# A change to a kernel

A Trainium2 kernel in raw Bass. Each change is traced through the code before it is run; then its result is given, and at the end why.

## The inputs

From the reference program:

~~~python
kernel_name = 'mk_audio_tower_d1_tok_audfeat512_r4_8d91f5'
~~~

The reference program's inputs, by name, type and shape:

~~~text
x: float32 [64, 196, 96]
L0_tok_kv_w: float32 [1152, 96]
L0_tok_kv_g: float32 [1152]
L0_tok_kv_b: float32 [1152]
L0_tok_kv_m: float32 [1152]
L0_tok_kv_v: float32 [1152]
L0_tok_q_w: float32 [384, 96]
L0_tok_q_g: float32 [384]
L0_tok_q_b: float32 [384]
L0_tok_q_m: float32 [384]
L0_tok_q_v: float32 [384]
L0_tok_proj_w: float32 [128, 768]
L0_tok_proj_g: float32 [128]
L0_tok_proj_b: float32 [128]
L0_tok_proj_m: float32 [128]
L0_tok_proj_v: float32 [128]
L0_tok_attention_biases: float32 [12, 196]
L0_tok_bias_idxs: int32 [49, 196]
L0_attn_W_Q: float32 [128, 128]
L0_attn_W_K: float32 [128, 128]
L0_attn_W_V: float32 [128, 128]
L0_attn_W_G: float32 [128, 128]
L0_attn_W_O: float32 [128, 128]
L0_attn_gn_weight: float32 [128]
L0_attn_gn_bias: float32 [128]
L0_ffn_gate_w: float32 [128, 16]
L0_ffn_w1: float32 [16, 128, 512]
L0_ffn_b1: float32 [16, 512]
L0_ffn_w2: float32 [16, 512, 128]
L0_ffn_b2: float32 [16, 128]
L0_ffn_sw1: float32 [128, 512]
L0_ffn_sb1: float32 [512]
L0_ffn_sw2: float32 [512, 128]
L0_ffn_sb2: float32 [128]
~~~

## The kernel

This version passes the check below. Parts that the changes do not touch are left out, as marked.

~~~python
import math
from contextlib import ExitStack
import numpy as np
import concourse.bass as bass
from concourse import mybir
F32 = mybir.dt.float32
BF16 = mybir.dt.bfloat16
I32 = mybir.dt.int32
ALU = mybir.AluOpType
ACT = mybir.ActivationFunctionType
AX = mybir.AxisListType
ds = bass.ds
B, RES, STRIDE = 64, 14, 2
N = RES * RES
NQ = (RES // STRIDE) ** 2
C = 96
CA = C + 1
H, KD, VD = 12, 32, 64
DH = H * VD
NOFF = N
HALF = N // 2
ROWS = H * NQ
CH = 5
CR = -(-ROWS // CH)
D = 128
T2 = 2 * NQ
NP = B // 2
T = B * NQ
# ... lines 29 to 35 left out
HC = HID // 128
CAP = T // E
TH = CAP // 2
EC = 8
ROW = D + E
SA, SB_ = -(-CAP // 16), 16
SLOTS = SA * SB_
RING = 4
EG = 8
def chunk_rows(c):
    return min(CR, ROWS - c * CR)
def build(nc, d, out):
    with ExitStack() as ctx:
        tok_scope = ExitStack()
        scope = [ctx]
        def sb(name, shape, dt=F32):
            return scope[0].enter_context(nc.sbuf_tensor(name, shape, dt))
        def sem(name):
            return ctx.enter_context(nc.semaphore(name))
        psum = ctx.enter_context(nc.psum_tensor("psum", [128, 8, 512], F32))
        bank = [psum[:, k, :] for k in range(8)]
# ... lines 57 to 63 stand in the diff
        head_mask = sb("head_mask", [D, RH])
        decay = sb("decay", [T2, RH, T2])
        gn_w, gn_b = sb("gn_w", [T2, D]), sb("gn_b", [T2, D])
        gate_w = sb("gate_w", [D, E])
        sw1, sw2 = sb("sw1", [D, HID]), sb("sw2", [128, HC, D])
        sb1, sb2 = sb("sb1", [128, HC]), sb("sb2", [T2, D])
        same_expert = sb("same_expert", [128, 128])
        before = sb("before", [128, 128])
        iota_slot = sb("iota_slot", [T2, SB_])
        tok_col = sb("tok_col", [T2, 1])
        tile_num = sb("tile_num", [T2, TG, EC])
# ... lines 75 to 81 stand in the diff
        par_qk = sb("par_qk", [KD, 4, 2 * H])
        s_qk = sb("s_qk", [KD, 2, 2 * H])
        q_aug = sb("q_aug", [KD, H, CA])
        k_aug = sb("k_aug", [KD, H, CA])
        qk_mat = sb("qk_mat", [CA, H, CA])
        NV = (DH + D) // 128
        par_v = sb("par_v", [128, 4, NV])
        s_v = sb("s_v", [128, 2, NV])
        s_diag = sb("s_diag", [128, 2, NV, 128])
        ones = sb("ones", [128, 128])
        proj_shift = sb("proj_shift", [T2, D])
        v_w = sb("v_w", [C, DH])
        v_aug = sb("v_aug", [CA, H, VD + 1])
        proj = sb("proj", [128, DH // 128, D])
        idx_i = sb("idx_i", [7, 7 * N], I32)
        idx_bf = sb("idx_bf", [7, 7 * N], BF16)
# ... lines 98 to 107 stand in the diff
        probs = sb("probs", [CR, 2, CH, N])
        neg_max = sb("neg_max", [CR, 2, CH])
        p_t = sb("p_t", [HALF, 2, ROWS])
        px_t = sb("px_t", [CA, H, T2])
        o_rec = sb("o_rec", [T2, 2, H // 2])
        o_sb = sb("o_sb", [T2, DH])
        o_u = sb("o_u", [T2, DH])
        o_a = sb("o_a", [T2, DH])
        three = sb("three", [T2, 1])
        a_t = sb("a_t", [128, DH // 128, T2])
        tok_scope.close()
        scope[0] = ctx
        hn_t = sb("hn_t", [D, T])
        hn_g = [sb(f"hn_g{p}", [D, GT]) for p in range(2)]
        rows = sb("rows", [T2, NP, ROW])
        logit = sb("logit", [T2, NP, E])
        lmax, lsum = sb("lmax", [T2, NP]), sb("lsum", [T2, NP])
        stats = sb("stats", [T2, TG, 6])
        mean_var = sb("mean_var", [T2, TG, 2])
        rstd = sb("rstd", [T2, TG])
        ln = sb("ln", [T2, TG, D])
# ... lines 129 to 181 left out
        small_in, wts2_in = sem("small_in"), sem("wts2_in")
# ... lines 183 to 189 left out
        (step, ln_step, gn_step, stat_step, var_ready, std_ready, ln_ready, lt_ready, lt_copied, q_ready, k_ready, k_copied, vg_ready, vg_copied, qm_made,
         sa_ready, sb_ready, sb_copied, sa_done, sb_done, pv_ready, ret_copied, c_ready, sq_ready, gvar_ready, gstd_ready, gn_ready,
         pool_step, z_done, zs_ready, zt_ready, zt_copied, wo_ready, h2_done, stats_done, sb2_added, l_var, l_std, hn_ready, hnt_ready, hnt_copied, hng_copied,
         rows_copied, lg_ready, lg_done, lx_ready, le_ready, pr_ready, xp_ready, xp_copied, sh_ready, sh_gelu, shy_ready, shy_taken, out_ready,
         cnt_ready, tot_ready, col_ready, off_ready, slot_ready, slot_taken, hot_ready, made_a, made_b, slots_split, place_ready, tile_even, tile_odd, list_ready, list_done, lr_ready, lr_done,
         table_out, list_out, list_in, idx_copied, tt_ready, tt_copied, eh_ready, eh_gelu, ey_ready, ey_taken, y_done,
         scattered) = (sem(n) for n in names)
        out_sent = [sem(f"out_sent{p}") for p in range(2)]
        tok_in = [sem(f"tok_in{p}") for p in range(RING)]
        ew_in = [sem(f"ew_in{p}") for p in range(RING)]
        out_rows = out.rearrange("(i p) c -> p i c", p=T2)
        const_in = sem("const_in")
        wts_in = sem("wts_in")
        bias_back = sem("bias_back")
        bias_stored = [sem(f"bias_stored{p}") for p in range(2)]
        ones_set, ones_made = sem("ones_set"), sem("ones_made")
        idx_spread, scale_ready, scale_used = sem("idx_spread"), sem("scale_ready"), sem("scale_used")
        x_in = [sem(f"x_in{p}") for p in range(2)]
        set_dve = sem("set_dve")
        set_act = sem("set_act")
        bank_read, parts_done = sem("bank_read"), sem("parts_done")
# ... lines 211 to 216 stand in the diff
        s_ready, s_taken = sem("s_ready"), sem("s_taken")
        ttr_done, exp_done = sem("ttr_done"), sem("exp_done")
        t_ready, pt_copied = sem("t_ready"), sem("pt_copied")
        px_ready, px_copied = sem("px_ready"), sem("px_copied")
        o_ready, o_read, o_rec_done = sem("o_ready"), sem("o_read"), sem("o_rec_done")
        u_ready, a_ready = sem("u_ready"), sem("a_ready")
        at_ready, at_copied = sem("at_ready"), sem("at_copied")
        h_ready, h_copied = sem("h_ready"), sem("h_copied")
        dve_waited, pool_waited = sem("dve_waited"), sem("pool_waited")
        idx_flat = d["idx"].rearrange("q k -> (q k)")
        W7 = 7 * N
        def row_of_h(g):
            return h_all[:, g, :]
        with nc.Block() as block:
            @block.sync
            def _(sp):
                sp.dma_start(iota_off[:], d["iota_off"]).then_inc(const_in, 16)
                sp.dma_start(bias_cols[:], d["bias_cols"]).then_inc(const_in, 16)
                sp.dma_start(ident[:], d["ident"]).then_inc(const_in, 16)
                sp.dma_start(idx_i[:], idx_flat.rearrange("(k n) -> k n", k=7)).then_inc(const_in, 16)
                sp.dma_start(par_qk[:], d["par_qk"]).then_inc(wts_in, 16)
                sp.dma_start(par_v[:], d["par_v"]).then_inc(wts_in, 16)
                sp.dma_start(q_w[:], d["q_w"]).then_inc(wts_in, 16)
                sp.dma_start(k_w[:], d["k_w"]).then_inc(wts_in, 16)
                sp.dma_start(v_w[:], d["v_w"]).then_inc(wts_in, 16)
                sp.dma_start(proj[:], d["proj"]).then_inc(wts_in, 16)
                def load_x(i, p):
                    sp.dma_start(x_t[p][0:C, :], d["x_t"][:, ds(i * 2 * N, 2 * N)]).then_inc(x_in[p], 16)
                    sp.dma_start(x_n[p][:, :, 0:C],
                                 d["x"][ds(i * 2, 2)].rearrange("b (s p) c -> p (b s) c", s=2)).then_inc(x_in[p], 16)
                load_x(0, 0)
# ... lines 248 to 262 stand in the diff
                    sp.dma_start(o[:], d[n]).then_inc(wts2_in, 16)
                for o, n in ((gn_w, "gn_w"), (gn_b, "gn_b"), (sb2, "sb2")):
                    sp.dma_start(o[:], d[n].partition_broadcast(T2)).then_inc(wts2_in, 16)
                with sp.Fori(1, NP // 2) as j:
                    for p in range(2):
                        sp.wait_ge(o_ready, 2 * (2 * j + p) - 2)
                        load_x(2 * j + p, p)
                sp.wait_ge(h_copied, NP)
                sp.wait_ge(rows_copied, NG)
                sp.wait_ge(pr_ready, 1)
                sp.dma_start(prob_rows.rearrange("(i p) c -> p i c", p=T2), rows[:, :, :]).then_inc(table_out, 16)
                def load_expert(e, p):
                    sp.dma_start(w1[p][:], d["w1"][ds(e, 1)].rearrange("e d h -> (e d) h")).then_inc(ew_in[p], 16)
                    sp.dma_start(w2[p][:], d["w2"][ds(e, 1)].rearrange("e k c n -> (e k) c n")).then_inc(ew_in[p], 16)
                    sp.dma_start(b1[p][:], d["b1"][ds(e, 1)].rearrange("e k c -> (e k) c")).then_inc(ew_in[p], 16)
                    sp.dma_start(b2[p][:], d["b2"][ds(e, 1)].rearrange("e n -> (e n)").partition_broadcast(TH)).then_inc(ew_in[p], 16)
                for e in range(RING):
                    load_expert(e, e)
                with sp.Fori(0, NG // 2) as j:
                    for p in range(2):
                        sp.wait_ge(out_ready, 2 * j + p + 1)
# ... lines 284 to 295 left out
            def _(pool):
# ... lines 297 to 303 left out
                nc.gpsimd.memset(ones[:], 1.0).then_inc(ones_made, 1)
# ... lines 305 to 315 left out
                def gate_input(g):
# ... lines 317 to 319 left out
                    nc.gpsimd.tensor_tensor(ret_n[:], ret_n[:], gn_b[:].unsqueeze(1).to_broadcast([T2, TG, D]), ALU.add).then_inc(pool_step, 1)
                    pool.wait_ge(pool_step, 2 * g + 2)
                    zg = gate_all[:, ds(TG * g, TG), :]
                    nc.gpsimd.tensor_tensor(zg, ret_n[:], zg, ALU.add).then_inc(z_done, 1)
# ... lines 324 to 338 left out
                nc.gpsimd.tensor_tensor(h_all[:], h_all[:], sb2[:].unsqueeze(1).to_broadcast([T2, NP, D]), ALU.add).then_inc(sb2_added, 1)
                def add_residual(g, p):
                    pool.wait_ge(shy_taken, g + 1)
                    nc.gpsimd.tensor_tensor(out_g[p][:], out_g[p][:], h_all[:, ds(TG * g, TG), :], ALU.add).then_inc(out_ready, 1)
# ... lines 343 to 361 left out
                    if not (isinstance(e, int) and e == 0):
                        pool.wait_ge(scattered, 32 * e)
                def scatter(e, p):
                    pool.wait_ge(y_done, 2 * e + 2)
                    pool.sem_inc(pool_waited, 1)
                    for s in range(2):
                        nc.gpsimd.indirect_dma_start(out=out, out_offset=bass.IndirectOffsetOnAxis(ap=idx_to[p][:, s:s + 1], axis=0),
                                                     in_=y[p][s][:], in_offset=None, compute_op=ALU.add).then_inc(scattered, 16)
                def step_expert(e, p):
                    gather((p - 1) % RING)
                    before_scattered(e)
                    scatter(e, p)
                for e in range(RING):
                    step_expert(e, e)
                with pool.Fori(1, E // RING - 1) as j:
                    for p in range(RING):
                        step_expert(RING * j + p, p)
                step_expert(E - RING, 0)
                for p in range(1, RING):
                    before_scattered(E - RING + p)
# ... lines 382 to 396 stand in the diff
                        nc.scalar.activation(s_qk[:, 0, :], s_qk[:, 0, :], ACT.Sqrt).then_inc(set_act, 1)
                def exps(k, kp):
                    for c in range(CH):
                        m = chunk_rows(c)
                        act.wait_ge(ttr_done, CH * k + c + 1)
                        nc.scalar.activation(probs[0:m, kp, c, :], probs[0:m, kp, c, :], ACT.Exp,
                                             bias=neg_max[0:m, kp, c:c + 1], scale=-1.0).then_inc(exp_done, 1)
                def copy_px(k, b, banks):
                    for a in range(2):
                        act.wait_ge(px_ready, 2 * k + a + 1)
                        nc.scalar.copy(px_t[:, a * 6:(a + 1) * 6, b * NQ:(b + 1) * NQ],
                                       m_bank[banks[a]][0:CA, 0:6 * NQ].rearrange("p (h q) -> p h q", h=6)).then_inc(px_copied, 1)
                def copy_at(i):
                    for a in range(2):
                        act.wait_ge(at_ready, 2 * i + a + 1)
                        nc.scalar.copy(a_t[:, 3 * a:3 * a + 3, :],
                                       m_bank[1 + a][:, 0:3 * T2].rearrange("p (c t) -> p c t", c=3)).then_inc(at_copied, 1)
                def relu(i):
                    act.wait_ge(o_read, 2 * i + 2)
                    nc.scalar.activation(o_u[:], o_sb[:], ACT.Relu, bias=three[:, 0:1]).then_inc(u_ready, 1)
                def body(i, first=False, last=False):
# ... lines 418 to 421 left out
                    if not last:
# ... lines 423 to 430 left out
                body(NP - 1, last=True)
# ... lines 432 to 463 left out
                def retention(g, first=False, last=False):
# ... lines 465 to 467 left out
                    if not last:
                        root_ln(g + 1)
                    scores_b(g, 3)
                    if not last:
# ... lines 472 to 475 left out
                    if not last:
# ... lines 477 to 485 left out
                retention(NG - 1, last=True)
# ... lines 487 to 527 left out
                def gelu_shared(g, p, first=False):
                    for c in range(HC):
# ... lines 530 to 532 left out
                        nc.scalar.activation(hid[p][:, c, :], bank[c][:, 0:GT], ACT.Gelu_apprx_tanh, bias=sb1[:, c:c + 1]).then_inc(sh_gelu, 1)
# ... lines 534 to 545 left out
                for j in range(TG):
                    act.wait_ge(made_a, j + 1)
                    nc.scalar.mul(hot_ap[:, j].rearrange("p c e a -> p c (e a)"), hot_a[:, j].rearrange("p c e a -> p c (e a)"), tok_col[:, 0:1]).then_inc(place_ready, 1)
                    if j % 2 == 0:
                        for c in range(EC):
                            ins = nc.scalar.mul(hot_at[:, j, c], hot_a[:, j, c], float(TG * c + j))
# ... lines 552 to 555 left out
                def gelu_expert(e, p):
                    for c in range(HC):
                        act.wait_ge(eh_ready, 2 * e + c // 2 + 1)
                        nc.scalar.activation(ehid[p % 2][:, c, :], bank[1 + c // 2][:, (c % 2) * CAP:(c % 2 + 1) * CAP], ACT.Gelu_apprx_tanh,
                                             bias=b1[p][:, c:c + 1]).then_inc(eh_gelu, 1)
                copy_tt(0, 0)
                with act.Fori(0, E // RING - 1) as j:
                    for p in range(RING):
                        gelu_expert(RING * j + p, p)
                        copy_tt(RING * j + p + 1, 1 - p % 2)
                for p in range(RING - 1):
                    gelu_expert(E - RING + p, p)
                    copy_tt(E - RING + p + 1, 1 - p % 2)
                gelu_expert(E - 1, RING - 1)
            @block.vector
            def _(dve):
                done = [0]
                def setup(ins):
                    done[0] += 1
                    ins.then_inc(set_dve, 1)
                    return done[0]
                def hot(k):
                    for u in range(2):
# ... lines 579 to 602 stand in the diff
                setup(nc.vector.tensor_scalar_add(s_qk[:, 0, :], par_qk[:, 3, :], EPS))
                setup(nc.vector.tensor_scalar_add(s_v[:, 0, :], par_v[:, 3, :], EPS))
                hot(2)
                for n, (s, par) in enumerate(((s_v, par_v), (s_qk, par_qk))):
                    dve.wait_ge(set_act, n + 1)
                    dve.wait_ge(set_dve, setup(nc.vector.reciprocal(s[:, 0, :], s[:, 0, :])))
                    dve.wait_ge(set_dve, setup(nc.vector.tensor_tensor(s[:, 0, :], s[:, 0, :], par[:, 0, :], ALU.mult)))
                    dve.wait_ge(set_dve, setup(nc.vector.tensor_tensor(s[:, 1, :], s[:, 0, :], par[:, 2, :], ALU.mult)))
                    dve.wait_ge(set_dve, setup(nc.vector.tensor_tensor(s[:, 1, :], par[:, 1, :], s[:, 1, :], ALU.subtract)))
                    if n == 0:
                        dve.wait_ge(set_dve, setup(nc.vector.tensor_scalar(s[:, 0, NV - 1:NV], s[:, 0, NV - 1:NV], 1.0 / 6.0, None, ALU.mult)))
                        for k in range(2):
                            setup(nc.vector.tensor_tensor(s_diag[:, k], ident[:].unsqueeze(1).to_broadcast([128, NV, 128]),
                                                          s[:, k, :].unsqueeze(2).to_broadcast([128, NV, 128]), ALU.mult))
                        assert done[0] == DIAG_STEPS
                    else:
                        dve.wait_ge(set_dve, setup(nc.vector.tensor_scalar(s[:, :, 0:H], s[:, :, 0:H], -(KD ** -0.5), None, ALU.mult)))
                    hot(3 + n)
                for o, w, n in ((q_aug, q_w, 0), (k_aug, k_w, H)):
                    setup(nc.vector.tensor_tensor(o[:, :, 0:C], w[:], s_qk[:, 0, n:n + H].unsqueeze(2).to_broadcast([KD, H, C]), ALU.mult))
                    setup(nc.vector.tensor_copy(o[:, :, C], s_qk[:, 1, n:n + H]))
# ... lines 624 to 643 left out
                def add_bias(k, kp, first=False, chunks=range(CH)):
                    if not first and 0 in chunks:
                        dve.wait_ge(t_ready, 3 * k - 3)
                    for c in chunks:
                        m = chunk_rows(c)
# ... lines 649 to 651 left out
                        ins = nc.vector.tensor_tensor_reduce(
                            out=probs[0:m, kp, c, :], in0=s_bank[c // 2][0:m, (c % 2) * N:(c % 2 + 1) * N],
                            in1=bias_neg[0:m, c, :], scale=1.0, scalar=3.0e38, op0=ALU.add, op1=ALU.min,
                            accum_out=neg_max[0:m, kp, c:c + 1])
                        ins.then_inc(ttr_done, 1)
                def copy_pt(k, kk, t):
                    if True:
                        w = chunk_cols(t)
                        dve.wait_ge(t_ready, 3 * k + t + 1)
                        nc.vector.tensor_copy(p_t[:, :, 2 * CR * t:2 * CR * t + w],
                                              t_bank[(3 * kk + t) % 2][0:HALF, 0:4 * CR].rearrange("p (s r) -> p s r", s=2)[:, :, 0:w]).then_inc(pt_copied, 1)
                def copy_g(i, g):
                    if True:
                        dve.wait_ge(g_ready, 3 * i + g + 1)
                        nc.vector.tensor_copy(g_t[:, :, 4 * g * NQ:4 * (g + 1) * NQ].rearrange("p b (h q) -> p h b q", h=4),
# ... lines 667 to 677 left out
                def take_h(i):
                    dve.wait_ge(h_ready, i + 1)
                    nc.vector.tensor_tensor(row_of_h(i), m_bank[2][0:T2, 0:D], proj_shift[:], ALU.add).then_inc(h_copied, 1)
# ... lines 681 to 685 left out
                def body(i, first=False, second=False, last=False):
                    add_bias(2 * i + 1, 1, first=first)
                    copy_pt(2 * i, 0, 0)
                    copy_pt(2 * i, 0, 1)
                    if not last:
                        copy_g(i + 1, 0)
                        copy_g(i + 1, 1)
                    copy_pt(2 * i, 0, 2)
                    if not last:
                        copy_g(i + 1, 2)
                    for t in range(2):
                        copy_pt(2 * i + 1, 1, t)
                    if not last:
                        add_bias(2 * i + 2, 0, chunks=range(0, 2))
                    copy_pt(2 * i + 1, 1, 2)
                    if not last:
                        add_bias(2 * i + 2, 0, chunks=range(2, CH))
                    if not first:
                        hard_swish(i - 1, first=second)
                    take_o(i, first=first)
                    if not first:
# ... lines 707 to 718 stand in the diff
                with dve.Fori(2, NP - 1) as i:
                    body(i)
                body(NP - 1, last=True)
                hard_swish(NP - 1)
                take_h(NP - 1)
                dve.wait_ge(wts2_in, WTS2)
                LN1 = 2 * TG + 1
                GN1 = 4
                def moments(g):
                    for u in range(TG):
                        nc.vector.bn_stats(stats[:, u, :], h_all[:, ds(TG * g + u, 1), :].rearrange("p a c -> p (a c)")).then_inc(ln_step, 1)
                    dve.wait_ge(ln_step, LN1 * g + TG)
                    dve.sem_inc(dve_waited, 1)
                    for u in range(TG):
                        nc.vector.bn_aggr(mean_var[:, u, :], stats[:, u, :]).then_inc(ln_step, 1)
                    dve.wait_ge(ln_step, LN1 * g + 2 * TG)
                    nc.vector.tensor_scalar_add(rstd[:], mean_var[:, :, 1], EPS).then_inc(var_ready, 1)
                def normalise(g, first=False):
                    dve.wait_ge(std_ready, g + 1)
                    nc.vector.reciprocal(rstd[:], rstd[:]).then_inc(ln_step, 1)
                    dve.wait_ge(ln_step, LN1 * g + LN1)
                    if not first:
                        dve.wait_ge(lt_ready, g)
                    for u in range(TG):
                        ins = nc.vector.tensor_scalar(ln[:, u, :], h_all[:, ds(TG * g + u, 1), :].rearrange("p a c -> p (a c)"),
                                                      mean_var[:, u, 0:1], rstd[:, u:u + 1], ALU.subtract, ALU.mult)
                    ins.then_inc(ln_ready, 1)
                def group_norm_a(g):
                    dve.wait_ge(ret_copied, g + 1)
                    nc.vector.tensor_reduce(gmean[:], ret[:], AX.X, ALU.add).then_inc(gn_step, 1)
# ... lines 749 to 751 left out
                    nc.vector.tensor_tensor(ret_c[:], ret[:], gmean[:].unsqueeze(2).to_broadcast([T2, TG * RH, RD]), ALU.subtract).then_inc(c_ready, 1)
                def group_norm_b(g):
                    dve.wait_ge(sq_ready, g + 1)
                    nc.vector.tensor_reduce(gstd[:], ret_sq[:], AX.X, ALU.add).then_inc(gn_step, 1)
                    dve.wait_ge(gn_step, GN1 * g + 3)
                    nc.vector.tensor_scalar(gstd[:], gstd[:], 1.0 / RD, EPS, ALU.mult, ALU.add).then_inc(gvar_ready, 1)
# ... lines 758 to 780 left out
                def retention(g, first=False, second=False, last=False):
# ... lines 782 to 788 left out
                    if not last:
                        moments(g + 1)
                    decay_a(g, 3)
                    if not last:
# ... lines 793 to 796 left out
                    if not last:
# ... lines 798 to 807 left out
                retention(NG - 1, last=True)
# ... lines 809 to 812 left out
                def residual(g, p):
                    dve.wait_ge(wo_ready, g + 1)
                    hg = h_all[:, ds(TG * g, TG), :]
                    nc.vector.tensor_tensor(hg, bank[1 + 2 * p][0:T2, :].rearrange("p (u c) -> p u c", u=TG), hg, ALU.add).then_inc(h2_done, 1)
# ... lines 817 to 841 left out
                def second_norm(g, p, first=False):
# ... lines 843 to 845 left out
                    for u in range(TG):
                        ins = nc.vector.tensor_scalar(hn[p][:, u, :], h_all[:, ds(TG * g + u, 1), :].rearrange("p a c -> p (a c)"),
                                                      mean_all[:, ds(TG * g + u, 1)], rstd_all[:, ds(TG * g + u, 1)], ALU.subtract, ALU.mult)
# ... lines 849 to 862 left out
                nc.vector.tensor_tensor(logit[:], logit[:], lmax[:].unsqueeze(2).to_broadcast([T2, NP, E]), ALU.subtract).then_inc(lx_ready, 1)
                dve.wait_ge(le_ready, 1)
                then(nc.vector.tensor_reduce(lsum[:], logit[:], AX.X, ALU.add))
# ... lines 866 to 879 left out
                def search(q, base):
                    nc.vector.tensor_tensor(cand[:], thr[:].to_broadcast([128, 3]), digit[:, 0, :], ALU.bitwise_or).then_inc(step, 1)
                    dve.wait_ge(step, base + 1)
                    for k, hits in enumerate((above, equal, sel)):
                        ins = nc.vector.tensor_scalar(hits[:], xp[:], cand[:, k:k + 1].bitcast(F32), None, ALU.is_ge, ALU.add, accum_out=cnt[:, k:k + 1])
# ... lines 885 to 903 left out
                nc.vector.tensor_scalar(above[:], xp[:], t_f, None, ALU.is_gt, ALU.add, accum_out=col[:, 0:1])
                then(nc.vector.tensor_scalar(equal[:], xp[:], t_f, None, ALU.is_equal))
                then(nc.vector.tensor_tensor_scan(scan_e[:], equal[:], equal[:], 0.0, ALU.add, ALU.bypass))
                nc.vector.tensor_copy(col[:, 1:2], scan_e[:, GT - 1:GT]).then_inc(col_ready, 1)
                dve.wait_ge(off_ready, 1)
                then(nc.vector.tensor_scalar(col[:, 2:3], bank[6][:, 8:9], -1.0, float(CAP), ALU.mult, ALU.add))
                then(nc.vector.tensor_tensor(col[:, 2:3], col[:, 2:3], bank[6][:, 16:17], ALU.subtract))
                then(nc.vector.scalar_tensor_tensor(out=sel[:], in0=scan_e[:], scalar=col[:, 2:3], in1=equal[:], op0=ALU.is_le, op1=ALU.mult))
                then(nc.vector.tensor_tensor(sel[:], sel[:], above[:], ALU.add))
                then(nc.vector.tensor_tensor_scan(scan_s[:], sel[:], sel[:], 0.0, ALU.add, ALU.bypass))
                nc.vector.tensor_copy(col[:, 3:4], scan_s[:, GT - 1:GT]).then_inc(col_ready, 1)
                dve.wait_ge(off_ready, 2)
                then(nc.vector.tensor_scalar(col[:, 2:3], bank[6][:, 24:25], -256.0, None, ALU.add))
                nc.vector.scalar_tensor_tensor(out=scan_e[:], in0=scan_s[:], scalar=col[:, 2:3], in1=sel[:], op0=ALU.add, op1=ALU.mult).then_inc(slot_ready, 1)
                dve.wait_ge(slot_taken, 1)
                then(nc.vector.tensor_scalar(slot[:], bank[4][0:T2, :].rearrange("p (j m) -> p j m", j=TG), 255.0, None, ALU.add))
# ... lines 920 to 923 left out
                def one_hot(j, o, a, w, made):
                    nc.vector.tensor_tensor(o[:, j], a[:, j, :].rearrange("p (e c) -> p c e", e=E).unsqueeze(3).to_broadcast([T2, EC, E, w]),
                                            iota_slot[:, 0:w].unsqueeze(1).unsqueeze(1).to_broadcast([T2, EC, E, w]), ALU.is_equal).then_inc(made, 1)
# ... lines 927 to 938 left out
                for g in range(2):
                    lt = list_t[:, g].rearrange("p e b -> p (e b)")
                    then(nc.vector.tensor_tensor(lt, bank[2 * g][0:EG * SA, 0:128], lt, ALU.add))
                then(nc.vector.tensor_tensor(list_t[:], list_t[:], diag[:].unsqueeze(1).to_broadcast([EG * SA, 2, EG, SB_]), ALU.mult))
                nc.vector.tensor_reduce(list_s[:], list_t[:].rearrange("p g e b -> p g b e"), AX.X, ALU.add).then_inc(list_done, 1)
# ... lines 944 to 952 left out
                def take_y(e, p, first=False, last=False):
                    dve.wait_ge(ey_ready, e + 1)
                    dve.wait_ge(ew_in[p], 64 * (e // RING + 1) if isinstance(e, int) else 16 * (e - p) + 64)
                    if not first:
                        dve.wait_ge(scattered, 32 * (e - RING + 1))
                    copy_idx(idx_to[p], e)
                    for s in range(2):
                        nc.vector.tensor_tensor(y[p][s][:], bank[3][0:TH, s * D:(s + 1) * D], b2[p][:], ALU.add).then_inc(ey_taken, 1)
                    for s in range(2):
                        dve.wait_ge(ey_taken, 2 * e + s + 1)
                        if s == 0 and not last:
                            copy_idx(idx_from[p], e + RING)
                        nc.vector.tensor_scalar(y[p][s][:], y[p][s][:], tok[p][s][:, ds(D + e, 1)], None, ALU.mult).then_inc(y_done, 1)
                for e in range(RING):
                    take_y(e, e, first=True)
                with dve.Fori(1, E // RING - 1) as j:
                    for p in range(RING):
                        take_y(RING * j + p, p)
                for p in range(RING):
                    take_y(E - RING + p, p, last=True)
# ... lines 973 to 981 stand in the diff
                    ins.then_inc(idx_spread, 1)
                def spread_scale(k):
                    for o, lo, hi in ((bank[2][:, 0:384], 0, 3), (bank[3][:, 0:384], 3, 6), (bank[2][:, 384:512], 6, 7)):
                        ins = nc.tensor.matmul(o, ones[:], s_diag[:, k, lo:hi, :].rearrange("p a b -> p (a b)"), start=True, stop=True)
                    ins.then_inc(scale_ready, 1)
# ... lines 987 to 1004 stand in the diff
                        pe.wait_ge(set_dve, DIAG_STEPS)
                        spread_scale(0)
                    if k == 5:
                        pe.wait_ge(scale_used, 1)
                        spread_scale(1)
                pe.wait_ge(set_dve, SETUP_STEPS)
                for h in range(H):
                    ins = nc.tensor.matmul(m_bank[h // 4][0:CA, (h % 4) * CA:(h % 4 + 1) * CA], q_aug[:, h, :], k_aug[:, h, :], start=True, stop=True)
                    if h % 4 == 3:
                        ins.then_inc(mat_ready, 1)
                def g_product(i, g, p, first=False):
                    if g == 0:
                        pe.wait_ge(x_in[p], 32 * (i // 2 + 1) if isinstance(i, int) else 16 * (i - p) + 32)
                    if first:
                        pe.wait_ge(mat_copied, 3)
                    elif isinstance(i, int) and i == 1:
                        pe.wait_ge(g_copied, g + 1)
                    elif g < 2:
                        pe.wait_ge(o_read, 2 * i - 3 + g)
                    elif not (isinstance(i, int) and i == 2):
# ... lines 1025 to 1030 left out
                def s_product(k, b, p, first=False, chunks=range(CH)):
                    for c in chunks:
                        m = chunk_rows(c)
                        if c % 2 == 0 and not first:
                            pe.wait_ge(ttr_done, CH * (k - 1) + min(c + 2, CH))
                        ins = nc.tensor.matmul(s_bank[c // 2][0:m, (c % 2) * N:(c % 2 + 1) * N], g_t[:, b, c * CR:c * CR + m],
                                               x_t[p][:, b * N:(b + 1) * N], start=True, stop=True)
                        if c % 2 == 1 or c == CH - 1:
                            ins.then_inc(s_ready, 1)
                def turn_probs(k, kp, f0, first=False, groups=range(3)):
                    for t in groups:
                        pe.wait_ge(exp_done, CH * k + min(2 * t + 2, CH))
                        if not (first and t < 2):
                            pe.wait_ge(pt_copied, 3 * k + t - 1)
                        for c in range(2 * t, min(2 * t + 2, CH)):
                            m = chunk_rows(c)
                            for s in range(2):
                                o = s * 2 * CR + (c - 2 * t) * CR
                                ins = nc.tensor.transpose(t_bank[(f0 + t) % 2][0:HALF, o:o + m], probs[0:m, kp, c, s * HALF:(s + 1) * HALF], ident[0:m, 0:m])
                        ins.then_inc(t_ready, 1)
                def px_product(k, b, p, banks, waits):
                    for a in range(2):
                        pe.wait_ge(pt_copied, 3 * k + 2 + a)
                        waits(a)
                        for s in range(2):
                            ins = nc.tensor.matmul(m_bank[banks[a]][0:CA, 0:6 * NQ], x_n[p][:, 2 * b + s, :], p_t[:, s, a * 6 * NQ:(a + 1) * 6 * NQ],
# ... lines 1057 to 1077 left out
                def body(i, p, first=False, last=False):
                    s_product(2 * i + 1, 1, p)
                    turn_probs(2 * i, 0, 0, first=first, groups=range(0, 2))
                    if not last:
# ... lines 1082 to 1084 left out
                    if not last:
                        g_product(i + 1, 2, 1 - p)
                    def before_px0(a):
                        if not last:
# ... lines 1089 to 1093 left out
                    if not last:
# ... lines 1095 to 1097 left out
                    if not last:
                        s_product(2 * i + 2, 0, 1 - p, chunks=range(2, CH))
                    def before_px1(a):
                        if a == 0:
                            pe.wait_ge(px_copied, 4 * i + 1)
                        elif last:
# ... lines 1104 to 1127 left out
                body(NP - 1, 1, last=True)
# ... lines 1129 to 1174 left out
                def retention(g, first=False, last=False):
# ... lines 1176 to 1182 left out
                    if not last:
                        turn_ln(g + 1)
                    values(g, 3)
                    if not last:
# ... lines 1187 to 1194 left out
                retention(NG - 1, last=True)
# ... lines 1196 to 1350 left out
def chunk_cols(t):
    return sum(chunk_rows(c) for c in range(2 * t, min(2 * t + 2, CH)))
def constants():
    f = np.float32
    t = np.arange(T2)
    diff = (t[None, :] - t[:, None]).astype(f)
    causal = (diff >= 0) & (t[None, :] // NQ == t[:, None] // NQ)
    gammas = 1.0 - np.exp2(-5.0 - np.arange(RH, dtype=f))
    decay = np.where(causal[:, None], np.exp(diff[:, None] * np.log(gammas)[None, :, None]), 0.0) / np.sqrt(f(RD))
    r = np.arange(128)
    same = r[:, None] // EC == r[None, :] // EC
    return {
        "decay": decay.astype(f),
        "head_mask": (np.arange(D)[:, None] // RD == np.arange(RH)[None, :]).astype(f),
        "same_expert": same.astype(f),
        "before": (same & (r[:, None] < r[None, :])).astype(f),
        "iota_slot": np.tile(np.arange(SB_, dtype=f), (T2, 1)),
        "tok_col": np.arange(T2, dtype=f)[:, None],
        "tile_num": np.tile((TG * np.arange(EC)[None, :] + np.arange(TG)[:, None]).astype(f)[None], (T2, 1, 1)),
        "diag": np.repeat((np.arange(EG * SA)[:, None] // SA == np.arange(EG)[None, :]).astype(f)[:, :, None], SB_, 2),
    }
def kernel(**inputs):
    import concourse.bacc as _bacc
    from concourse import mybir as _mybir
    from concourse.bass_utils import run_bass_kernel_spmd as _run
    a = {k: np.asarray(v) for k, v in inputs.items()}
    kv = a["L0_tok_kv_w"].reshape(H, KD + VD, C)
    def per_head(name, lo, hi):
        return a["L0_tok_kv_" + name].reshape(H, KD + VD)[:, lo:hi]
    arrays = {
        "x": a["x"],
# ... lines 1382 to 1388 stand in the diff
        "v_w": kv[:, KD:].transpose(2, 0, 1).reshape(C, DH),
        "proj": a["L0_tok_proj_w"].T.reshape(DH // 128, 128, D).transpose(1, 0, 2),
        "w_q": a["L0_attn_W_Q"], "w_k": a["L0_attn_W_K"], "w_o": a["L0_attn_W_O"],
        "w_vg": np.concatenate([a["L0_attn_W_V"], a["L0_attn_W_G"]], 1),
        "gn_w": a["L0_attn_gn_weight"], "gn_b": a["L0_attn_gn_bias"],
        "gate_w": a["L0_ffn_gate_w"], "sw1": a["L0_ffn_sw1"],
        "sw2": a["L0_ffn_sw2"].reshape(HC, 128, D).transpose(1, 0, 2),
        "sb1": a["L0_ffn_sb1"].reshape(HC, 128).T, "sb2": a["L0_ffn_sb2"],
        "w1": a["L0_ffn_w1"], "w2": a["L0_ffn_w2"].reshape(E, HC, 128, D).transpose(0, 2, 1, 3),
        "b1": a["L0_ffn_b1"].reshape(E, HC, 128).transpose(0, 2, 1), "b2": a["L0_ffn_b2"],
        **constants(),
        "par_qk": np.stack([np.concatenate([a["L0_tok_q_" + n].reshape(H, KD).T, per_head(n, 0, KD).T], 1) for n in "gbmv"], 1),
        "par_v": np.stack([np.concatenate([per_head(n, KD, KD + VD).reshape(-1), a["L0_tok_proj_" + n]]).reshape(-1, 128).T for n in "gbmv"], 1),
    }
    nc = _bacc.Bacc("TRN2", target_bir_lowering=False, num_devices=1)
    feed, d = {}, {}
    for name, v in arrays.items():
        v = np.ascontiguousarray(v)
        feed[f"in_{name}_dram"] = v
        d[name] = nc.dram_tensor(f"in_{name}_dram", v.shape, _mybir.dt.from_np(v.dtype), kind="ExternalInput").ap()
    out = nc.dram_tensor("out_dram", (T, D), F32, kind="ExternalOutput").ap()
    build(nc, d, out)
    r = _run(nc, [feed], core_ids=[0])
    return r.results[0]["out_dram"].reshape(B, NQ, D)
~~~

## The check

Each version is built for the chip and then run in the instruction-level simulator with its race detector on. The run must end, and the outputs must be finite and agree with the reference within bounds. A version can fail by a data race, a semaphore race, a deadlock, NaN or inf, wrong values, a read of memory that it has not written, or a refusal by the build. The simulator fills memory that was never written with NaN and refuses most reads of bytes that still belong to an earlier tile. The race detector takes semaphore waits and drains, with what follows from them, as order. Queue order serves between TensorE's matmuls and transposes, except in the row-tile case below; on another engine it does not order a compute instruction's write after an earlier compute instruction's read, whatever the distance. It also counts as data races, when nothing orders them, two engines on one PSUM bank and 32-partition quadrant, reads included; two matmuls from different row tiles of one tiling mode into one bank and quadrant; and two Pool instructions in which different Q7 cores both read or both write the same 16 partitions, the cores being counted from each operand's start partition. A wait on an engine's compute instruction covers its earlier compute instructions. Most reads of SBUF or PSUM bytes last written under another tensor's name are refused, padding included.

## Change 1, to the kernel above

~~~diff
--- before.py
+++ after.py
@@ -57,7 +57,7 @@
         s_bank, t_bank, m_bank = bank[0:3], bank[3:5], bank[5:8]
         prob_rows = nc.dram_tensor("prob_rows", [T, ROW], F32).ap()
         list_d = nc.dram_tensor("list_scratch", [E, SLOTS], F32).ap()
-        bias_d = nc.dram_tensor("bias_scratch", [3, H, NQ * N], F32).ap()
+        bias_d = nc.dram_tensor("bias_scratch", [H, NQ * N], F32).ap()
         ident = sb("ident", [128, 128])
         w_q, w_k, w_o = (sb(n, [D, D]) for n in ("w_q", "w_k", "w_o"))
         w_vg = sb("w_vg", [D, 2 * D])
@@ -75,7 +75,8 @@
         diag = sb("diag", [EG * SA, EG, SB_])
         h_all = sb("h_all", [T2, NP, D])
         scope[0] = tok_scope
-        iota_off = sb("iota_off", [HALF, 2])
+        iota_off = sb("iota_off", [HALF, 2, 2])
+        off_gap = sb("off_gap", [HALF, 2, 343])
         bias_cols = sb("bias_cols", [HALF, 2, H])
         q_w = sb("q_w", [KD, H, C])
         k_w = sb("k_w", [KD, H, C])
@@ -98,10 +99,9 @@
         pick_row = sb("pick_row", [7, 7, HALF], BF16)
         onehot = [sb(f"onehot{p}", [HALF, 2, 7 * N], BF16) for p in range(2)]
         bias_rest = sb("bias_rest", [HALF, 2, H])
-        bias_parts = sb("bias_parts", [HALF, 2, 3, 32], BF16)
-        bias_out = sb("bias_out", [96, 2, 7 * N])
+        bias_parts = sb("bias_parts", [HALF, 2, 3, H], BF16)
+        bias_out = sb("bias_out", [H, 2, 7 * N])
         bias_neg = sb("bias_neg", [CR, CH, N])
-        bias_low = sb("bias_low", [CR, 2, CH, N])
         x_t = [sb(f"x_t{p}", [CA, 2 * N]) for p in range(2)]
         x_n = [sb(f"x_n{p}", [HALF, 4, CA]) for p in range(2)]
         g_t = sb("g_t", [CA, 2, ROWS])
@@ -211,6 +211,7 @@
         mat_ready = sem("mat_ready")
         mat_copied = sem("mat_copied")
         hot_made, idx_cast = sem("hot_made"), sem("idx_cast")
+        gap_made, hot_last_made = sem("gap_made"), sem("hot_last_made")
         bias_mm = sem("bias_mm")
         bias_copied = sem("bias_copied")
         g_ready, g_copied = sem("g_ready"), sem("g_copied")
@@ -248,15 +249,12 @@
                 load_x(1, 1)
                 for k in range(2, 9):
                     sp.wait_ge(bias_copied, k - 1)
-                    for part in range(3):
-                        sp.dma_start(bias_d[part, :, (k - 2) * W7:(k - 1) * W7],
-                                     bias_out[32 * part:32 * part + H, k % 2, :]).then_inc(bias_stored[k % 2], 16)
-                sp.wait_ge(bias_stored[0], 4 * 48)
-                sp.wait_ge(bias_stored[1], 3 * 48)
-                for part, o in ((0, bias_neg[:]), (1, bias_low[:, 0]), (2, bias_low[:, 1])):
-                    flat = bias_d[part].rearrange("h (q k) -> (h q) k", k=N)
-                    sp.dma_start(o[:, 0:CH - 1, :], flat[0:(CH - 1) * CR].rearrange("(c p) k -> p c k", p=CR)).then_inc(bias_back, 16)
-                    sp.dma_start(o[0:chunk_rows(CH - 1), CH - 1, :], flat[(CH - 1) * CR:ROWS]).then_inc(bias_back, 16)
+                    sp.dma_start(bias_d[:, (k - 2) * W7:(k - 1) * W7], bias_out[:, k % 2, :]).then_inc(bias_stored[k % 2], 16)
+                sp.wait_ge(bias_stored[0], 4 * 16)
+                sp.wait_ge(bias_stored[1], 3 * 16)
+                flat = bias_d.rearrange("h (q k) -> (h q) k", k=N)
+                sp.dma_start(bias_neg[:, 0:CH - 1, :], flat[0:(CH - 1) * CR].rearrange("(c p) k -> p c k", p=CR)).then_inc(bias_back, 16)
+                sp.dma_start(bias_neg[0:chunk_rows(CH - 1), CH - 1, :], flat[(CH - 1) * CR:ROWS]).then_inc(bias_back, 16)
                 for o, n in ((w_q, "w_q"), (w_k, "w_k"), (w_vg, "w_vg"), (w_o, "w_o"), (head_mask, "head_mask"), (decay, "decay"),
                              (gate_w, "gate_w"), (sw1, "sw1"), (sw2, "sw2"), (sb1, "sb1"), (same_expert, "same_expert"),
                              (before, "before"), (iota_slot, "iota_slot"), (tok_col, "tok_col"), (tile_num, "tile_num"), (diag, "diag")):
@@ -382,15 +380,29 @@
                     scatter(E - RING + p, p)
             @block.scalar
             def _(act):
+                def hot_last(k):
+                    act.wait_ge(idx_spread, 2 * k + 2)
+                    if k >= 2:
+                        act.wait_ge(bias_mm, 4 * (k - 1))
+                    nc.scalar.activation(off_gap[:], psum[0:HALF, 6:8, 0:343], ACT.Abs, bias=iota_off[:, 1, 1:2]).then_inc(gap_made, 1)
+                    act.wait_ge(gap_made, k + 1)
+                    nc.scalar.activation(onehot[k % 2][:, 1, W7 // 2:W7].rearrange("p (a b) -> p a b", a=2), off_gap[:], ACT.Relu,
+                                         bias=ones[0:HALF, 0:1], scale=-1.0).then_inc(hot_last_made, 1)
+                act.wait_ge(const_in, 64)
+                act.wait_ge(ones_made, 1)
+                hot_last(0)
+                hot_last(1)
                 for k in range(7):
                     if k >= 2:
-                        act.wait_ge(bias_stored[k % 2], 48 * (k // 2))
+                        act.wait_ge(bias_stored[k % 2], 16 * (k // 2))
                     for n in range(4):
                         act.wait_ge(bias_mm, 4 * k + n + 1)
-                        last = nc.scalar.mul(bias_out[:, k % 2, n * 343:(n + 1) * 343], s_bank[n % 2][0:96, 0:343], -1.0)
+                        last = nc.scalar.mul(bias_out[:, k % 2, n * 343:(n + 1) * 343], s_bank[n % 2][0:H, 0:343], -1.0)
                         last.then_inc(bank_read, 1)
                     act.wait_ge(bank_read, 4 * (k + 1))
                     act.sem_inc(bias_copied, 1)
+                    if k < 5:
+                        hot_last(k + 2)
                     if k == 1:
                         act.wait_ge(set_dve, 2)
                         nc.scalar.activation(s_v[:, 0, :], s_v[:, 0, :], ACT.Sqrt).then_inc(set_act, 1)
@@ -579,24 +591,24 @@
                         dve.wait_ge(idx_spread, 2 * k + u + 1)
                         if k >= 2 and u == 0:
                             dve.wait_ge(bias_mm, 4 * (k - 1))
-                        for s in range(2):
+                        if u:
+                            dve.wait_ge(gap_made, k + 1)
+                        for s in range(2 - u):
                             ins = nc.vector.tensor_scalar(onehot[k % 2][:, s, u * W7 // 2:(u + 1) * W7 // 2].rearrange("p (a b) -> p a b", a=2),
-                                                          psum[0:HALF, 4 + 2 * u:6 + 2 * u, 0:343], iota_off[:, s:s + 1], None, ALU.is_equal)
+                                                          psum[0:HALF, 4 + 2 * u:6 + 2 * u, 0:343], iota_off[:, 0, s:s + 1], None, ALU.is_equal)
                         ins.then_inc(hot_made, 1)
                 dve.wait_ge(const_in, 64)
                 nc.vector.tensor_copy(idx_bf[:], idx_i[:]).then_inc(idx_cast, 1)
                 nc.vector.tensor_copy(pick_row[:], ident[0:7, 0:7].unsqueeze(2).to_broadcast([7, 7, HALF])).then_inc(idx_cast, 1)
-                nc.vector.memset(bias_parts[:], 0.0).then_inc(parts_done, 1)
+                nc.vector.tensor_copy(bias_parts[:, :, 0, :], bias_cols[:]).then_inc(parts_done, 1)
                 dve.wait_ge(parts_done, 1)
-                nc.vector.tensor_copy(bias_parts[:, :, 0, 0:H], bias_cols[:]).then_inc(parts_done, 1)
+                nc.vector.tensor_tensor(bias_rest[:], bias_cols[:], bias_parts[:, :, 0, :], ALU.subtract).then_inc(parts_done, 1)
                 dve.wait_ge(parts_done, 2)
-                nc.vector.tensor_tensor(bias_rest[:], bias_cols[:], bias_parts[:, :, 0, 0:H], ALU.subtract).then_inc(parts_done, 1)
+                nc.vector.tensor_copy(bias_parts[:, :, 1, :], bias_rest[:]).then_inc(parts_done, 1)
                 dve.wait_ge(parts_done, 3)
-                nc.vector.tensor_copy(bias_parts[:, :, 1, 0:H], bias_rest[:]).then_inc(parts_done, 1)
+                nc.vector.tensor_tensor(bias_rest[:], bias_rest[:], bias_parts[:, :, 1, :], ALU.subtract).then_inc(parts_done, 1)
                 dve.wait_ge(parts_done, 4)
-                nc.vector.tensor_tensor(bias_rest[:], bias_rest[:], bias_parts[:, :, 1, 0:H], ALU.subtract).then_inc(parts_done, 1)
-                dve.wait_ge(parts_done, 5)
-                nc.vector.tensor_copy(bias_parts[:, :, 2, 0:H], bias_rest[:]).then_inc(parts_done, 1)
+                nc.vector.tensor_copy(bias_parts[:, :, 2, :], bias_rest[:]).then_inc(parts_done, 1)
                 hot(0)
                 hot(1)
                 dve.wait_ge(wts_in, 6 * 16)
@@ -707,12 +719,7 @@
                         take_h(i - 1)
                 for g in range(3):
                     copy_g(0, g)
-                dve.wait_ge(bias_back, 96)
-                for part in range(2):
-                    nc.vector.tensor_tensor(bias_neg[:, 0:CH - 1], bias_neg[:, 0:CH - 1], bias_low[:, part, 0:CH - 1], ALU.add).then_inc(parts_done, 1)
-                    m = chunk_rows(CH - 1)
-                    nc.vector.tensor_tensor(bias_neg[0:m, CH - 1], bias_neg[0:m, CH - 1], bias_low[0:m, part, CH - 1], ALU.add).then_inc(parts_done, 1)
-                    dve.wait_ge(parts_done, 6 + 2 * (part + 1))
+                dve.wait_ge(bias_back, 32)
                 add_bias(0, 0, first=True)
                 body(0, first=True)
                 body(1, second=True)
@@ -973,9 +980,11 @@
             @block.tensor
             def _(pe):
                 def spread_index(n):
+                    k, u = n // 2, n % 2
                     if n >= 2:
                         pe.wait_ge(hot_made, n - 1)
-                    k, u = n // 2, n % 2
+                        if u:
+                            pe.wait_ge(hot_last_made, k)
                     for a in range(2):
                         ins = nc.tensor.matmul(bank[4 + 2 * u + a][0:HALF, 0:343], pick_row[:, k, :],
                                                idx_bf[:, (2 * u + a) * 343:(2 * u + a + 1) * 343], start=True, stop=True)
@@ -987,18 +996,21 @@
                 pe.wait_ge(idx_cast, 2)
                 spread_index(0)
                 spread_index(1)
-                pe.wait_ge(parts_done, 6)
+                pe.wait_ge(parts_done, 5)
                 for k in range(7):
                     if k < 6:
                         spread_index(2 * k + 2)
                         spread_index(2 * k + 3)
                     pe.wait_ge(hot_made, 2 * k + 2)
+                    pe.wait_ge(hot_last_made, k + 1)
                     for n in range(4):
                         if 4 * k + n >= 2:
                             pe.wait_ge(bank_read, 4 * k + n - 1)
-                        for s in range(2):
-                            ins = nc.tensor.matmul(s_bank[n % 2][0:96, 0:343], bias_parts[:, s].rearrange("p a b -> p (a b)"),
-                                                   onehot[k % 2][:, s, n * 343:(n + 1) * 343], start=(s == 0), stop=(s == 1))
+                        for part in range(3):
+                            for s in range(2):
+                                ins = nc.tensor.matmul(s_bank[n % 2][0:H, 0:343], bias_parts[:, s, part, :],
+                                                       onehot[k % 2][:, s, n * 343:(n + 1) * 343],
+                                                       start=(part == 0 and s == 0), stop=(part == 2 and s == 1))
                         ins.then_inc(bias_mm, 1)
                     if k == 3:
                         pe.wait_ge(ones_made, 1)
@@ -1382,7 +1394,7 @@
         "x_t": a["x"].reshape(B * N, C).T,
         "idx": a["L0_tok_bias_idxs"],
         "bias_cols": a["L0_tok_attention_biases"].T.reshape(2, HALF, H).transpose(1, 0, 2),
-        "iota_off": np.arange(NOFF, dtype=np.float32).reshape(2, HALF).T,
+        "iota_off": np.stack([np.arange(NOFF, dtype=np.float32).reshape(2, HALF).T * sign for sign in (1, -1)], 1).astype(np.float32),
         "ident": np.eye(128, dtype=np.float32),
         "q_w": a["L0_tok_q_w"].reshape(H, KD, C).transpose(1, 0, 2),
         "k_w": kv[:, :KD].transpose(1, 0, 2),
~~~

### Trace

1. The diff, hunk by hunk:
 - `bias_d` loses its leading 3 and becomes `[H, NQ*N]`.
 - `iota_off` becomes `[98,2,2]`; `off_gap` `[98,2,343]` is new.
 - `bias_parts` is `[98,2,3,12]`, `bias_out` is `[12,2,1372]`, and `bias_low` goes.
 - Semaphores `gap_made` and `hot_last_made` are added.
 - SP: one store per tile, waits 64 and 48, two reloads on `bias_back`.
 - ACT: `hot_last` reads banks 6 and 7 and writes `off_gap` and the `onehot` quarter (s=1, upper half). The multiply now covers 12 partitions.
 - DVE: `hot` skips that quarter and waits on `gap_made`. The `parts_done` chain has five steps, the additions of `bias_low` go, and the `bias_back` wait is 32.
 - PE: `spread_index` and the tile loop wait on `hot_last_made`. Six matmuls form each bias group, and `parts_done` is awaited at 5.
 - Host: `iota_off` is stacked with its negative.

2. Host layout. `arange(196).reshape(2,98).T` is [98,2], and the stack on axis 1 gives [98, sign, s]. `iota_off[:, 0, s:s+1]` is p+98s, as before. `iota_off[:, 1, 1:2]` is -(98+p). The first activation gives |idx-98-p| and the second gives relu(1-gap). Indices are integers up to 195, exact in bf16 and in fp32 PSUM, so the result is exactly 1 or 0, which is what `is_equal` gave.

3. Shapes in `hot_last`. The input `psum[0:HALF, 6:8, 0:343]` is [98,2,343], like `off_gap`. The output slice 686:1372, split by a=2, is [98,2,343] in bf16. Both activations take an fp32 [98,1] bias. ScalarE may read PSUM and write SBUF, and the Trainium skill (the advanced details page) allows one instruction to read several PSUM banks. The skill's ScalarE page lists Abs and Relu among the cheap functions in every table set.

4. First reads on ACT. `iota_off` comes by DMA and is covered by `act.wait_ge(const_in, 64)`, the total of four loads. `ones` comes from the Pool memset and is covered by `act.wait_ge(ones_made, 1)`. Lines 297 to 303, ahead of that memset, are left out.

5. Does Abs k overwrite `off_gap` while Relu k-1 still reads it? Queue order on ACT would not serve. Abs k waits for `idx_spread` 2k+2, raised by `spread_index(2k+1)`, which waits for `hot_last_made` k. For k=1: `idx_spread` 4 comes from n=3, which waits `hot_last_made` 1, so Relu 0 is complete. For k=6: 14 comes from n=13, which waits 6. Abs to Relu within a tile is ordered by `act.wait_ge(gap_made, k + 1)`.

6. Can ACT and DVE meet in banks 6 and 7? DVE, u=1, waits for `gap_made` k+1, so it reads after Abs k. Abs k+1 needs n=2k+3, which waits `hot_made` n-1 = 2k+2, that is DVE's u=1 read of tile k. PE's write at n=2k+3 is behind both reads, since `hot_last_made` k+1 follows Abs k. DVE's u=0 reads use banks 4 and 5, and ACT's multiplies use banks 0 and 1. After tile 6 the `mat` products reuse banks 5 to 7; PE has by then waited `hot_last_made` 7 and `hot_made` 14.

7. `onehot` reuse. For k≥2 ACT waits `bias_mm` 4(k-1), which is reached when tile k-2 is finished: 4 for k=2 and 20 for k=6. DVE takes the same wait at u=0. DVE writes s=0 and s=1 below 686 and s=0 above; ACT writes s=1 above. All four quarters are filled, disjointly. PE waits for both `hot_made` 2k+2 and `hot_last_made` k+1.

8. Is there a cycle at the start? PE issues n=0 and 1. ACT makes tile 0, and DVE's u=1 passes on `gap_made` 1. In tile 0 PE issues n=2 (`hot_made` 1) and n=3 (`hot_made` 2, `hot_last_made` 1), then its matmuls. At n=2 of that tile it waits `bank_read` 1. ACT first does `hot_last(1)`, whose `idx_spread` 4 is already issued, then multiplies.

9. A middle trip holds the Sqrt. ACT at k=1 runs `hot_last(3)` before raising `set_act`. It needs `idx_spread` 8, from n=7, which needs `hot_made` 6 (DVE `hot(2)`) and `hot_last_made` 3 (ACT, end of k=0). `hot(2)` stands ahead of DVE's `set_act` wait, and the `gap_made` 3 that it needs from ACT is already present. Its `bias_mm` 8 comes from PE tile 1, before n=7. No cycle forms.

10. The last trips. `hot_last(5)` at ACT k=3 needs `idx_spread` 12, from PE tile 4, hence `hot_made` 10 from `hot(4)`. PE tile 3's `spread_scale(0)` waits for `ones_made` 1 and for `DIAG_STEPS`, the latter met before `hot(3)`. `hot_last(6)` at k=4 needs 14, from PE tile 5, hence `hot(5)`, whose `gap_made` 6 came at ACT k=3. `hot(6)` needs `gap_made` 7, available from there. The order of DVE in lines 624 to 643 is not shown; PE already needed `hot(5)` at that place.

11. The split. `parts_done` runs: copy 1, subtract 2, copy 3, subtract 4, copy 5. Each dependent step is preceded by its wait at 1, 2, 3 or 4, the in-place subtraction of `bias_rest` included (3 covers the copy that reads it). All of `bias_parts` is written, so the lost memset leaves no gap. PE's wait of 5 equals the total.

12. Bias groups. lhsT [98,12] and rhs [98,343] are bf16, and the output is 12x343 in one bank. `start` is true only at part 0, s 0; five matmuls accumulate. Groups alternate between banks 0 and 1, and PE issues each group's six matmuls from `start` to `stop` before the next group begins, so no other group's start falls inside one. `bank_read` 4k+n-1 covers the multiply of the group two earlier. The sum of three bf16 pieces in fp32 replaces the later additions, and rounding differences are tiny.

13. Stores. Seven of them: even k 2,4,6,8 give 64, odd k give 48, as awaited. ACT k=2 waits 16 and k=6 waits 48, the third store of its slot. The next store on a slot's semaphore starts only after that slot's multiplies, so no increments mix. The reload views `bias_d` as 588 rows of 196: 4*118=472 rows, then 116. Two loads make 32, matching `dve.wait_ge(bias_back, 32)`. `add_bias` reads only m rows, so rows 116 and 117 of the last chunk stay untouched.

14. What went with `bias_low`: four additions and their `parts_done` waits, which guarded only those in-place sums. DMA is now the last writer of `bias_neg`, and its wait stands. Space per partition falls by 7840 bytes for `bias_low` and rises by 2744 for `off_gap`, so tok buffers shift beneath the late scope. The new buffers' readers finish before PE leaves the bias loop or before `bias_back`, well ahead of the late writes.

15. Nothing printed fails. The riskiest new access is Abs on banks 6 and 7 beside DVE's read of them, closed by `dve.wait_ge(gap_made, k + 1)` one way and by PE's `hot_made` wait the other. Reuse of `off_gap` is closed by `pe.wait_ge(hot_last_made, k)`. The forecast is a pass, with a small remainder for the unprinted lines.

Verdict before the run: it passes the check (chance of passing: 90 in 100).

### Result

The version passed the check.

## Why change 1 passed

A near version failed with a data race:

~~~text
PsumBankConflict: PSUM bank conflict (core 0): Activation READ(psum) and the earlier DVE READ(psum) both use PSUM bank 6, partitions 0-31, and nothing orders them: the earlier instruction is DVE instruction #10 and engine Activation is only synchronized with DVE instructions through #2.
[cut]
~~~

From that version to this one:

~~~diff
--- before.py
+++ after.py
@@ -592,4 +592,6 @@
                         if k >= 2 and u == 0:
                             dve.wait_ge(bias_mm, 4 * (k - 1))
+                        if u:
+                            dve.wait_ge(gap_made, k + 1)
                         for s in range(2 - u):
                             ins = nc.vector.tensor_scalar(onehot[k % 2][:, s, u * W7 // 2:(u + 1) * W7 // 2].rearrange("p (a b) -> p a b", a=2),
~~~

The change gives the upper-half `onehot` quarter with s=1 to ScalarE. So two engines now read banks 6 and 7 for each tile: ACT through `psum[0:HALF, 6:8, 0:343]` in the Abs, and DVE through `psum[0:HALF, 4 + 2 * u:6 + 2 * u, 0:343]` at u=1. Both start from the same `idx_spread` value, 2k+2, which orders neither against the other.

`dve.wait_ge(gap_made, k + 1)` under `if u:` supplies that order: DVE reads only after Abs k has completed. In the other direction, Abs k+1 waits for `idx_spread` 2k+4. PE raises that in `spread_index(2k+3)`, after `pe.wait_ge(hot_made, n - 1)`, which is 2k+2 and thus covers DVE's read of tile k.

The near version lacks exactly those two lines. Its message names an Activation read and a DVE read of bank 6, partitions 0-31, with nothing between them. Counted in the printed DVE code, instruction #10 is the u=1 `is_equal` of `hot(0)`, after two casts, five steps of the split and two `is_equal` at u=0, and #2 is the last one that `idx_cast` covers. The pair is Abs and that `is_equal` of tile 0. The rule is in the message and in the Trainium skill's PSUM page: two engines on one bank and 32-partition quadrant collide, reads against reads included. That page reports error 1004 and mostly wrong data for colliding readers on trn2. This kernel on a chip: not run.

The trace in hindsight. The forecast was right. Step 6 decided it: it orders DVE's read after Abs k by `gap_made` k+1, and Abs k+1 after that read by `hot_made` 2k+2. The near run confirms that the wait is needed. Recounted: step 5's `idx_spread` 4 and 14, step 9's 8, step 10's 12 and 14, step 11's five `parts_done`, step 13's 64, 48, 472 and 116, and step 14's 7840 and 2744 bytes all hold. Steps 4 (what precedes the `ones` memset), 10 (DVE's order in the lines left out) and 14 (placement of later buffers) rested partly on unprinted code. The pass settles, for the simulator, the doubts about deadlock and about buffers shifted by the smaller scope.

To carry over. When part of one engine's PSUM reading moves to another engine, check that the two reads of the same bank and quadrant are ordered both ways: within a tile, and from one tile's late reader to the next tile's early one. A shared wait on the producer orders neither reader against the other.
